# A change to a kernel

A Trainium2 kernel in raw Bass. Each change is traced through the code before it is run; then its result is given, and at the end why.

## The inputs

The reference program's inputs, by name, type and shape:

~~~text
x: float32 [64, 64, 256]
ctx_1024: float32 [64, 64, 128]
g_xattn: float32 [1]
g_ffn: float32 [1]
L0_xattn_Wq: float32 [256, 256]
L0_xattn_bq: float32 [256]
L0_xattn_Wk: float32 [128, 256]
L0_xattn_bk: float32 [256]
L0_xattn_Wv: float32 [128, 256]
L0_xattn_bv: float32 [256]
L0_xattn_Wkv_dca: float32 [128, 512]
L0_xattn_bkv_dca: float32 [512]
L0_xattn_qn_w: float32 [16]
L0_xattn_qn_b: float32 [16]
L0_xattn_kn_w: float32 [16]
L0_xattn_kn_b: float32 [16]
L0_xattn_kn_dca_w: float32 [16]
L0_xattn_kn_dca_b: float32 [16]
L0_xattn_Wo: float32 [256, 256]
L0_xattn_bo: float32 [256]
L0_ffn_gate_weight: float32 [8, 256]
L0_ffn_w_gate: float32 [8, 176, 256]
L0_ffn_w_up: float32 [8, 176, 256]
L0_ffn_w_down: float32 [8, 256, 176]
L0_ffn_sw_gate: float32 [352, 256]
L0_ffn_sw_up: float32 [352, 256]
L0_ffn_sw_down: float32 [256, 352]
~~~

## The kernel

This version passes the check below. Parts that the changes do not touch are left out, as marked.

~~~python
from contextlib import ExitStack
import concourse.bass as bass
from concourse import mybir
ALU = mybir.AluOpType
ACT = mybir.ActivationFunctionType
AX = mybir.AxisListType
F32 = mybir.dt.float32
F32R = mybir.dt.float32r
I32 = mybir.dt.int32
P = 128
def gated_cross_attention_and_moe(nc, a, out):
    T, D = a["x"].shape
    W = D + 2
    NS = 64
    NQ = T // NS
    NM, ND = 48, 16
    NK = NM + ND
    HD = 16
    H = D // HD
    NT = T // P
    DC = D // P
    G = P // 32
    LATE = 8
    NX = 8
    EARLY = 4
    NG = 8
    SCALE = float(HD) ** -0.5
    RSQRT_SEED = 0x5F3759DF
    E = a["gateT"].shape[1]
    EBITS = (E - 1).bit_length()
    F = 176
    FS = 2 * F
    NE = (2 * T + E * (P - 1)) // P
    NE += -NE % 8
    CUTS = {"sh": [(k, min(k + P, FS)) for k in range(0, FS, P)], "ex": [(k, min(k + P, F)) for k in range(0, F, P)]}
    CUTS["late"] = CUTS["sh"]
    with ExitStack() as ctx:
        def sb(name, shape, dt=F32):
            return ctx.enter_context(nc.sbuf_tensor(name, shape, dt))
        def pb(name, shape, dt=F32):
            return ctx.enter_context(nc.psum_tensor(name, shape, dt))
        def sem(name):
            return ctx.enter_context(nc.semaphore(name))
        ident = sb("ident", [P, P])
        proj = [sb(f"proj_{n}", [P, 8, D], F32R) for n in "hl"]
        WQ, WKM, WVM, WKD, WVD, WO = 0, 2, 3, 4, 5, 6
        rows_r = sb("rows_r", [64, 4 * D], F32R)
        masks_r = sb("masks_r", [64, P], F32R)
        vecs = sb("vecs", [P, 6])
        gates = sb("gates", [P, 2])
        tg = sb("tg", [P, 2])
        par_mask = sb("par_mask", [P, 2])
# ... lines 53 to 58 left out
        WALL = a["w_all"].shape[1]
        PIECE = 384
        NPIECE = WALL // PIECE
# ... lines 62 to 67 left out
        gu, dn, sgu, sdn = views
        assert at == WALL and WALL % PIECE == 0 and NPIECE <= NT
        yTs = [sb(f"yT_{n}", [P, 2, 2, 2, NK], F32R) for n in "hl"]
        xTs = [sb(f"xT_{n}", [P, 2, DC, P], F32R) for n in "hl"]
        hTs = [sb(f"hT_{n}", [P, 2, 3, P], F32R) for n in "hl"]
        idx = sb("idx", [P, NX, 2], mybir.dt.uint32)
        dest = sb("dest", [P, 4, 1], mybir.dt.uint32)
        c15 = sb("c15", [P, 2 * H + 1])
        pad_row = sb("pad_row", [P, W])
        X = sb("X", [P, NT, D])
# ... lines 78 to 84 left out
        ARENA = 10 * 1024 + 992
        arena = sb("arena", [P, ARENA])
        used = [0]
        def take(*shape, dt=F32):
            n = 1
            for d in shape:
                n *= d
            at, used[0] = used[0], used[0] + n
            assert used[0] <= ARENA
            ap = arena[:, at:at + n]
            if dt != F32:
                ap = ap.bitcast(dt)
            names = "abcde"[:len(shape)]
            return ap.rearrange("p (" + " ".join(names) + ") -> p " + " ".join(names),
                                **dict(zip(names, shape))) if len(shape) > 1 else ap
        y_in = take(2, P)
        stage = take(2, PIECE)
        xn = take(2, D)
        sq = take(2 * D)
        NV = 2 * H + 1
        var = take(2, NV)
        hv = take(2, NV)
        seed = take(2, NV, dt=I32)
        ya = take(2, NV)
        yt = take(2, NV)
# ... lines 110 to 113 left out
        S = take(2, G, 4, NK)
# ... lines 115 to 117 left out
        PT = take(G, DC, P)
# ... lines 119 to 130 left out
        x2_row = take(NX, W)
        x2 = x2_row[:, :, 0:D]
        rows_in = take(4, W)
        y_sb = take(4, D)
        assert used[0] >= g_end
        rank_off = take(4)
        pad_off = take(4)
        token_e1 = take(NT, 2)
        tri = take(P)
        ones = take(P)
        j_idx = take(NE)
        place_value = take(NE)
        lg = take(NT, E)
        oh1 = take(NT, E)
        oh2 = take(NT, E)
        both = take(NT, E)
        pfx = take(NT, E)
        cumA = take(NT, E)
        cumB = take(NT, E)
        cand = take(NT, E)
        r1 = take(NT)
        r2 = take(NT)
        w1 = take(NT)
        w2 = take(NT)
        wsum = take(NT)
        pos1f = take(NT)
        pos2f = take(NT)
        pos1 = take(NT, dt=I32)
        pos2 = take(NT, dt=I32)
        tiles_f = take(E)
        tiles_i = take(E, dt=I32)
        endA = take(E)
        endB = take(E)
        start = take(E)
        ge_end = take(NE, E)
        te_f = take(NE)
        te8 = take(NE // 8)
        te = take(NE // 8, dt=I32)
        pS = pb("pS", [P, G, 512])
        p_sc = pS[:, :, 0:256]
        p_pt = pS[:, :, 256:512]
        pQK = pb("pQK", [P, 512])
        pV = pb("pV", [P, 512])
        p_v = pV[:, 0:D]
        p_logits = pV[:, 256:256 + NT * E]
        pT = pb("pT", [P, 2, DC, P])
        p_x = pT[:, 0].rearrange("p c n -> p (c n)")
        pCO = pb("pCO", [P, 512])
        p_c = pCO[:, 0:256].rearrange("p (c n) -> p c n", c=DC)
        p_o = pCO[:, 256:512]
        s_w, s_k = sem("weights_loaded"), sem("constants_loaded")
        s_x = [sem(f"x_loaded{n}") for n in range(4)]
        s_id = sem("identity_made")
        s_ws = [sem(f"staged{n}") for n in range(2)]
        s_high, s_split = sem("weights_high"), sem("weights_split")
        s_yz, s_yh = sem("y_zeros"), sem("y_high")
# ... lines 187 to 192 left out
        s_rx, s_rs_, s_oh, s_cnt = sem("router_exp_in"), sem("router_step"), sem("choices_ready"), sem("counts_ready")
        s_re, s_pos, s_te = sem("router_exp"), sem("positions_ready"), sem("tile_experts_ready")
        s_sc1 = [sem(f"rows_scattered{n}") for n in range(NX)]
        s_xs = [sem(f"expert_rows_loaded{n}") for n in range(4)]
        s_ys = [sem(f"expert_rows_stored{n}") for n in range(4)]
        s_g = [sem(f"outputs_loaded{n}") for n in range(NG)]
        s_second, s_dest = sem("rank_known"), sem("destination_ready")
        s_idx = sem("places_copied")
        s_cmb, s_o1 = sem("combined"), sem("first_added")
        s_os = [sem(f"tile_stored{n}") for n in range(NG)]
        ffn = {k: {n: sem(f"{k}_{n}") for n in
                   ("x", "xt", "xh", "xl", "gu", "silu", "h", "ht", "hh", "hl", "y", "yd")} for k in ("sh", "ex", "late")}
        s_yl = [sem(f"y_loaded{n}") for n in range(2)]
        s_y = sem("y_spread")
# ... lines 207 to 226 left out
        def ge(eng, s, value):
            if not isinstance(value, int) or value > 0:
                eng.wait_ge(s, value)
        def settle(eng):
            eng.sem_inc(s_passed[eng], 1)
        def over_tiles(eng, step, n=NT, unroll=2, low=0, ahead=2, behind=1):
            first = max(unroll, -(-behind // unroll) * unroll)
            rounds = max(0, (n - ahead - first) // unroll)
            for i in range(low, min(first, n + max(behind, 2))):
                step(i, i % unroll)
            if rounds:
                with eng.Fori(first // unroll, first // unroll + rounds) as r:
                    for b in range(unroll):
                        step(r * unroll + b, b)
            for i in range(first + rounds * unroll, n + max(behind, 2)):
                step(i, i % unroll)
        def over_attention(eng, step):
            over_tiles(eng, step, NT, 4, -3, 4, behind=5)
        def passes(t, b, each, ring=4):
            return (t // ring) * each if isinstance(t, int) else (t - b) * (each // ring)
        def at_tile(ap, t, width=1):
            return ap[:, t * width:(t + 1) * width] if isinstance(t, int) else ap[:, bass.ds(t * width, width)]
        def real(t, n=NT):
            return not isinstance(t, int) or 0 <= t < n
        def heads(ap):
            return ap.rearrange("p (h d) -> p h d", d=HD)
        xs = nc.dram_tensor("rows_by_expert", [NE * P, W], F32, kind="Internal").ap()
        ys = nc.dram_tensor("outputs_by_token", [2 * T + 4 * P, D], F32, kind="Internal").ap()
        def row_tile(dram, t):
            return dram[t * P:(t + 1) * P] if isinstance(t, int) else dram[bass.ts(t, P)]
        bank = [pS[:, 0, :], pS[:, 1, :], pS[:, 2, :], pS[:, 3, :], pQK[:], pV[:],
                pT[:].rearrange("p a c n -> p (a c n)"), pCO[:]]
        def gate_up(k, b):
            if k != "ex":
                return bank[2 * b][:, 0:FS], bank[2 * b + 1][:, 0:FS]
            return bank[2 * b][:, 0:F], bank[2 * b][:, F:2 * F]
        p_xT, p_hT, p_y = bank[4], bank[5], bank[6]
        def with_more(step, after):
            def more(i, b):
                step(i, b)
                for f in after.get(i, ()) if isinstance(i, int) else ():
                    f()
            return more
        def ffn_pe(pe, k, n, after={}):
            U = 8
# ... lines 272 to 277 left out
            def load_expert(t, tb):
                if tb == 0:
                    r = t // 8
                    pe.reg_load(eight, te[0:1, r:r + 1] if isinstance(t, int) else te[0:1, bass.ds(r, 1)])
                pe.reg_alu(regs[tb % 4], eight, EBITS * tb, ALU.logical_shift_right)
                pe.reg_alu(regs[tb % 4], regs[tb % 4], (1 << EBITS) - 1, ALU.bitwise_and)
            def products(dst, pairs):
                last = len(pairs) - 1
                for m, ((xh, xl), (wh, wl)) in enumerate(pairs):
                    pe.matmul(dst, xh, wl, start=(m == 0), stop=False)
                    pe.matmul(dst, xl, wh, start=False, stop=False)
                    r = pe.matmul(dst, xh, wh, start=False, stop=(m == last))
                return r
            def step(i, b):
                b2, o = b % 2, 1 - b % 2
                def transpose_x(t, tb):
                    if k != "ex":
                        pe.wait_ge(s["x"], t + 1)
                        src = x2[:, tb, :] if k == "sh" else x2_late[:, tb % 4, :]
                    else:
                        r = tb % 4
                        pe.wait_ge(s_xs[r], passes(t, r, 16) + 16)
                        src = rows_in[:, r, :]
                    ge(pe, s["xl"], t)
                    for c in range(DC):
                        m = pe.transpose(p_xT[:, c * P:(c + 1) * P], src[:, c * P:(c + 1) * P], ident[:])
                    m.then_inc(s["xt"], 1)
                if isinstance(i, int) and i == 0:
                    transpose_x(0, 0)
                    if k == "ex":
# ... lines 308 to 310 left out
                if real(i - 1, n):
                    pe.wait_ge(s["h"], i)
                    ge(pe, s["hl"], i - 1)
                    for m, (k0, k1) in enumerate(cuts):
                        r = pe.transpose(p_hT[0:k1 - k0, m * P:(m + 1) * P], hid[:, o, k0:k1], ident[:])
                    r.then_inc(s["ht"], 1)
                if real(i, n):
# ... lines 318 to 320 left out
                    if k != "ex":
                        for m, dst in enumerate(gate_up(k, b2)):
                            r = products(dst, [(x[c], [w[:, c, m * FS:(m + 1) * FS] for w in sgu]) for c in range(DC)])
                    else:
                        e = pe.snap(regs[b % 4], min_val=0, max_val=E - 1)
                        cols = bass.ds(e * (2 * F), 2 * F)
                        r = products(bank[2 * b2][:, 0:2 * F], [(x[c], [w[:, c, cols] for w in gu]) for c in range(DC)])
                    r.then_inc(s["gu"], 1)
                if k == "ex" and real(i + 1, n):
                    load_expert(i + 1, (b + 1) % 8)
                if real(i - 2, n):
                    t = i - 2
                    pe.wait_ge(s["hl"], t + 1)
                    ge(pe, s["yd"], t)
                    h = [(hTs[0][0:k1 - k0, b2, m, :], hTs[1][0:k1 - k0, b2, m, :]) for m, (k0, k1) in enumerate(cuts)]
                    if k != "ex":
                        w = [[w[0:k1 - k0, m, :] for w in sdn] for m, (k0, k1) in enumerate(cuts)]
                    else:
                        e = pe.snap(regs[(b - 2) % 4], min_val=0, max_val=E - 1)
                        w = [[w[0:k1 - k0, m, bass.ds(e * D, D)] for w in dn] for m, (k0, k1) in enumerate(cuts)]
                    products(p_y[:, 0:D], list(zip(h, w))).then_inc(s["y"], 1)
            over_tiles(pe, with_more(step, after), n, U)
        def ffn_act(act, k, n):
            s, cuts = ffn[k], CUTS[k]
            def high_x(t, b):
                act.wait_ge(s["xt"], t + 1)
                ge(act, s["gu"], t - 1)
                act.activation(xTs[0][:, b].rearrange("p c n -> p (c n)"), p_xT[:, 0:D], ACT.Copy).then_inc(s["xh"], 1)
            def step(i, b):
                e, o = b % 2, 1 - b % 2
                if isinstance(i, int) and i == 0:
                    high_x(0, 0)
                if real(i + 1, n):
                    high_x(i + 1, o)
                if real(i - 1, n):
                    act.wait_ge(s["ht"], i)
                    ge(act, s["y"], i - 2)
                    for m, (k0, k1) in enumerate(cuts):
                        r = act.activation(hTs[0][0:k1 - k0, o, m, :], p_hT[0:k1 - k0, m * P:(m + 1) * P], ACT.Copy)
                    r.then_inc(s["hh"], 1)
                if real(i, n):
                    act.wait_ge(s["gu"], i + 1)
                    ge(act, s["h"], i - 1)
                    act.activation(sg[:, e, 0:cuts[-1][1]], gate_up(k, e)[0], ACT.Silu).then_inc(s["silu"], 1)
                if k == "ex" and real(i - 2, n):
                    act.wait_ge(s["y"], i - 1)
                    r = (b - 2) % 4
                    ge(act, s_ys[r], passes(i - 2, r, 16))
                    act.activation(y_sb[:, r, :], p_y[:, 0:D], ACT.Copy).then_inc(s["yd"], 1)
            over_tiles(act, step, n, 4)
        def ffn_dve(dve, k, n, make_x, after={}, makes=None):
            U = NX if k == "sh" else 4
            s, cuts = ffn[k], CUTS[k]
            def rest_x(t, b):
                dve.wait_ge(s["xh"], t + 1)
                ge(dve, s["gu"], t - 1)
                dve.tensor_tensor(xTs[1][:, b].rearrange("p c n -> p (c n)"), p_xT[:, 0:D],
                                  xTs[0][:, b].rearrange("p c n -> p (c n)").bitcast(F32), ALU.subtract).then_inc(s["xl"], 1)
            def step(i, b):
                e, o = b % 2, 1 - b % 2
                if isinstance(i, int) and i == 0:
                    if make_x:
                        for t in range(3):
                            make_x(t, t)
                    rest_x(0, 0)
                if real(i + 1, n):
                    rest_x(i + 1, o)
                if real(i - 1, n):
                    dve.wait_ge(s["hh"], i)
                    ge(dve, s["y"], i - 2)
                    for m, (k0, k1) in enumerate(cuts):
                        r = dve.tensor_tensor(hTs[1][0:k1 - k0, o, m, :], p_hT[0:k1 - k0, m * P:(m + 1) * P],
                                              hTs[0][0:k1 - k0, o, m, :].bitcast(F32), ALU.subtract)
                    r.then_inc(s["hl"], 1)
                if real(i, n):
                    dve.wait_ge(s["silu"], i + 1)
                    ge(dve, s["ht"], i - 1)
                    w = cuts[-1][1]
                    dve.tensor_tensor(hid[:, e, 0:w], sg[:, e, 0:w], gate_up(k, e)[1], ALU.mult).then_inc(s["h"], 1)
                if make_x and real(i + 3, makes or n):
                    make_x(i + 3, (b + 3) % U)
                if k == "ex" and real(i, n):
                    dve.wait_ge(s_xs[b], passes(i, b, 16) + 16)
                    dve.tensor_scalar(rank_off[:, b:b + 1], rows_in[:, b, D + 1:W], at_tile(te_f, i), 1.0,
                                      ALU.not_equal, ALU.mult).then_inc(s_second, 1)
                    dve.tensor_scalar(pad_off[:, b:b + 1], rows_in[:, b, D + 1:W], -1.0, float(P * b),
                                      ALU.is_equal, ALU.mult).then_inc(s_second, 1)
                    dve.wait_ge(s_second, 2 * i + 2)
                    ge(dve, s_ys[b], passes(i, b, 16))
                    dve.scalar_tensor_tensor(out=dest[:, b, :], in0=rank_off[:, b:b + 1], scalar=rows_in[:, b, D:D + 1],
                                             in1=pad_off[:, b:b + 1], op0=ALU.add, op1=ALU.add).then_inc(s_dest, 1)
                if k != "ex" and real(i - 2, n):
                    t = i - 2 if k == "sh" else i - 2 + NT - LATE
                    dve.wait_ge(s["y"], i - 1)
                    dve.scalar_tensor_tensor(out=X[:, t, :], in0=p_y[:, 0:D], scalar=tg[:, 1:2], in1=X[:, t, :],
                                             op0=ALU.mult, op1=ALU.add).then_inc(s["yd"], 1)
            over_tiles(dve, with_more(step, after), n, U, ahead=3)
        def router(dve):
            count = [0]
            p_counts = bank[7].rearrange("p (n t e) -> p n t e", n=2, e=E)
            sums = {}
            def done(ins):
                count[0] += 1
                ins.then_inc(s_rs_, 1)
                dve.wait_ge(s_rs_, count[0])
            def over_e(v):
                return v.unsqueeze(2).broadcast_to([P, NT, E])
            def over_t(v):
                return v.unsqueeze(1).broadcast_to([P, NT, E])
            def exponents():
                dve.wait_ge(s_lg, NT)
                dve.tensor_copy(token_e1[:, :, 0], tok_idx[:])
                p_lg = p_logits.rearrange("p (t e) -> p t e", e=E)
                done(dve.tensor_reduce(r1, p_lg, AX.X, ALU.max))
                dve.tensor_tensor(lg, p_lg, over_e(r1), ALU.subtract).then_inc(s_rx, 1)
            def choose():
                dve.wait_ge(s_re, 1)
                done(dve.tensor_reduce(r1, lg, AX.X, ALU.add))
                done(dve.reciprocal(r1, r1))
                done(dve.tensor_tensor(lg, lg, over_e(r1), ALU.mult))
                e1 = token_e1[:, :, 1]
                for w, oh, e in ((w1, oh1, e1), (w2, oh2, r2)):
                    done(dve.tensor_reduce(w, lg, AX.X, ALU.max))
                    done(dve.tensor_tensor(cand, lg, over_e(w), ALU.is_lt))
                    done(dve.scalar_tensor_tensor(out=cand, in0=cand, scalar=float(E), in1=over_t(e_idx[:]), op0=ALU.mult, op1=ALU.add))
                    done(dve.tensor_reduce(e, cand, AX.X, ALU.min))
                    done(dve.tensor_tensor(oh, over_t(e_idx[:]), over_e(e), ALU.is_equal))
                    if w is w1:
                        done(dve.scalar_tensor_tensor(out=lg, in0=oh, scalar=-2.0, in1=lg, op0=ALU.mult, op1=ALU.add))
                dve.tensor_tensor(both, oh1, oh2, ALU.add).then_inc(s_oh, 1)
                dve.tensor_scalar(x2_row[:, 0:EARLY, D:W], token_e1[:, 0:EARLY, :], 1.0, None, ALU.mult)
            def weights():
                done(dve.tensor_tensor(wsum, w1, w2, ALU.add))
                done(dve.tensor_scalar(wsum, wsum, 1e-20, None, ALU.add))
                done(dve.reciprocal(wsum, wsum))
                done(dve.tensor_tensor(w1, w1, wsum, ALU.mult))
                done(dve.tensor_tensor(w2, w2, wsum, ALU.mult))
            def prefix():
                dve.wait_ge(s_cnt, 1)
                done(dve.tensor_copy(cumA, p_counts[:, 1]))
                src, dst, d = cumA, cumB, 1
                while d < NT:
                    done(dve.tensor_copy(dst[:, 0:d, :], src[:, 0:d, :]))
                    done(dve.tensor_tensor(dst[:, d:NT, :], src[:, d:NT, :], src[:, 0:NT - d, :], ALU.add))
                    src, dst, d = dst, src, 2 * d
                done(dve.tensor_tensor(pfx, src, p_counts[:, 0], ALU.add))
                done(dve.tensor_tensor(pfx, pfx, p_counts[:, 1], ALU.subtract))
                sums["tiles"] = src
            def starts():
                src = sums["tiles"]
                done(dve.tensor_scalar(tiles_f, src[:, NT - 1, :], float(P - 1), None, ALU.add))
                done(dve.tensor_copy(tiles_i, tiles_f))
                done(dve.tensor_scalar(tiles_i, tiles_i, 7, None, ALU.arith_shift_right))
                done(dve.tensor_copy(tiles_f, tiles_i))
                done(dve.tensor_copy(endA, tiles_f))
                a_, b_, d = endA, endB, 1
                while d < E:
                    done(dve.tensor_copy(b_[:, 0:d], a_[:, 0:d]))
                    done(dve.tensor_tensor(b_[:, d:E], a_[:, d:E], a_[:, 0:E - d], ALU.add))
                    a_, b_, d = b_, a_, 2 * d
                done(dve.tensor_tensor(start, a_, tiles_f, ALU.subtract))
                done(dve.tensor_scalar(start, start, float(P), None, ALU.mult))
                done(dve.tensor_tensor(pfx, pfx, over_t(start), ALU.add))
                sums["ends"] = a_
            def positions():
                for oh, pf, pos in ((oh1, pos1f, pos1), (oh2, pos2f, pos2)):
                    done(dve.tensor_tensor(cand, oh, pfx, ALU.mult))
                    done(dve.tensor_reduce(pf, cand, AX.X, ALU.add))
                    if pf is pos1f:
                        done(dve.tensor_copy(pos, pf))
                    else:
                        dve.tensor_copy(pos, pf).then_inc(s_pos, 1)
            def tile_experts():
                dve.wait_ge(s_tri, 4 * 16)
                a_ = sums["ends"]
                done(dve.tensor_tensor(ge_end, j_idx.unsqueeze(2).broadcast_to([P, NE, E]),
                                       a_.unsqueeze(1).broadcast_to([P, NE, E]), ALU.is_ge))
                done(dve.tensor_reduce(te_f, ge_end, AX.X, ALU.add))
                done(dve.tensor_scalar(te_f, te_f, float(E - 1), None, ALU.min))
                done(dve.tensor_tensor(ge_end[:, :, 0], te_f, place_value, ALU.mult))
                done(dve.tensor_reduce(te8, ge_end[:, :, 0].rearrange("p (r m) -> p r m", m=8), AX.X, ALU.add))
                dve.tensor_copy(te, te8).then_inc(s_te, 1)
            return exponents, choose, prefix, starts, positions, weights, tile_experts
        N_W, N_K = 9 * 16, 4 * 16
        Q = NT // 4
        @block.sync
        def _(sp):
            def load_y(t, b):
                if real(t):
                    ge(sp, s_y, t - 1)
                    src = a["ctxT"][:, bass.ts(t, P)] if not isinstance(t, int) else a["ctxT"][:, t * P:(t + 1) * P]
                    sp.dma_start(y_in[:, b, :], src).then_inc(s_yl[b], 16)
            for dst, src in (
                (w_in[:, WQ:WQ + DC], a["wq"].rearrange("(c p) n -> p c n", p=P)),
                (w_in[:, WKM:WKM + 4], a["wkv"].rearrange("w p n -> p w n")),
                (rows, a["rows"]), (vecs[:], a["vecs"]), (par_mask[:], a["par_mask"]), (row_masks, a["row_masks"]),
                (w_in[:, WO:WO + DC], a["wo"].rearrange("(c p) n -> p c n", p=P)),
                (gates[:, 0:1], a["g_xattn"].rearrange("(a n) -> a n", a=1).partition_broadcast(P)),
                (gates[:, 1:2], a["g_ffn"].rearrange("(a n) -> a n", a=1).partition_broadcast(P)),
# ... lines 520 to 531 left out
            def attention_io(i, b):
# ... lines 533 to 536 left out
                if real(i - 2):
                    t = i - 2
                    sp.wait_ge(s_res, t + 1)
                    sp.dma_start(X[:, t, :] if isinstance(t, int) else X[:, bass.ds(t, 1), :].rearrange("p a d -> p (a d)"),
                                 xm[:, b % 2, :]).then_inc(s_xw[b % 2], 16)
                if isinstance(i, int) and i == 2:
                    sp.wait_ge(s_zero, 2)
                    sp.wait_ge(s_k, N_K)
# ... lines 545 to 550 left out
            def load_rows(j, b):
                if real(j, NE):
                    ge(sp, ffn["ex"]["xt"], j - 3)
                    ge(sp, s_dest, j - 3)
                    sp.dma_start(rows_in[:, b, :], row_tile(xs, j)).then_inc(s_xs[b], 16)
            def expert_io(i, b):
                load_rows(i + 3, (b + 3) % 4)
            for done in s_sc1:
                sp.wait_ge(done, NT // NX * 32)
            for j in range(3):
                load_rows(j, j)
            over_tiles(sp, expert_io, NE, 4, ahead=3)
            def load_outputs(t, b):
                if real(t):
                    ge(sp, s_os[b], passes(t, b, 16, NG))
                    both_ranks = ys[0:2 * T, :].rearrange("(t r) d -> t (r d)", r=2)
                    sp.dma_start(g[:, b].rearrange("p r d -> p (r d)"), row_tile(both_ranks, t)).then_inc(s_g[b], 16)
            def store_out(t, b):
                if real(t):
                    sp.wait_ge(s_cmb, t + 1)
                    sp.dma_start(row_tile(out, t), g[:, b, 1, :]).then_inc(s_os[b], 16)
            AHEAD = NG - 2
            def combine_io(i, b):
                load_outputs(i + AHEAD, (b + AHEAD) % NG)
                store_out(i, b)
            for done in s_ys:
                sp.wait_ge(done, NE // 4 * 16)
            for t in range(AHEAD):
                load_outputs(t, t)
            over_tiles(sp, combine_io, unroll=NG, ahead=AHEAD)
            for done in s_os:
                sp.wait_ge(done, NT // NG * 16)
        @block.gpsimd
        def _(pool):
# ... lines 585 to 595 left out
            def spread_y(t, b):
                ge(pool, s_yl[b], (t - b) * 8 + 16 if not isinstance(t, int) else (t // 2 + 1) * 16)
                ge(pool, s_proj, t - 1)
                settle(pool)
                yi = y_in[:, b, :].rearrange("p (s k) -> p s k", s=2)
                for n, (k0, k1) in enumerate(((0, NM), (NM, NK))):
                    m = pool.tensor_copy(yTs[0][:, b, n, :, k0:k1], yi[:, :, k0:k1])
                m.then_inc(s_yh, 1)
                pool.wait_ge(s_yh, t + 1)
                for n, (k0, k1) in enumerate(((0, NM), (NM, NK))):
                    m = pool.tensor_tensor(yTs[1][:, b, n, :, k0:k1], yi[:, :, k0:k1],
                                           yTs[0][:, b, n, :, k0:k1].bitcast(F32), ALU.subtract)
                m.then_inc(s_y, 1)
            def newton(t, b):
# ... lines 610 to 612 left out
                for n in range(3):
                    src = y0 if n == 0 else ya[:, b, :]
                    if n:
                        pool.wait_ge(s_nw, chain + 4 * n)
# ... lines 617 to 622 left out
                    if n == 0:
                        ge(pool, s_qk, min(t - 1, NT) if isinstance(t, int) else t - 1)
                        ge(pool, s_n2, t - 6)
                    pool.tensor_tensor(ya[:, b, :], src, yt[:, b, :], ALU.mult).then_inc(s_nw, 1)
                pool.wait_ge(s_nw, chain + 12)
                pool.sem_inc(s_rs, 1)
            def normalise(t, b):
                pool.wait_ge(s_rd, t + 1)
                for n, (k0, k1) in enumerate(((0, NM), (NM, NK))):
                    p = S[:, b, :, :, k0:k1].rearrange("p g c k -> p (g c) k")
                    r = den[:, b, n, :].unsqueeze(2).broadcast_to([P, H, k1 - k0])
                    pool.tensor_tensor(p, p, r, ALU.mult).then_inc(s_nm, 1)
            def step(i, b):
                even, odd = b % 2, (b + 1) % 2
                if real(i + 3):
                    spread_y(i + 3, odd)
                if real(i + 2, NT + 5):
                    newton(i + 2, even)
                if real(i):
                    normalise(i, even)
                if real(i, NPIECE):
                    pool.wait_ge(s_high, i + 1)
                    settle(pool)
                    pool.tensor_tensor(at_tile(w_all[1], i, PIECE), stage[:, even, :],
                                       at_tile(w_all[0], i, PIECE).bitcast(F32), ALU.subtract).then_inc(s_split, 1)
            over_attention(pool, step)
            pool.wait_ge(s_zf, 16)
            pool.wait_ge(s_pos, 1)
            def places(i, b):
                for n, pos in enumerate((pos1, pos2)):
                    m = pool.tensor_copy(idx[:, b, n:n + 1], pos[:, i:i + 1] if isinstance(i, int) else pos[:, bass.ds(i, 1)])
                m.then_inc(s_idx, 1)
                return [bass.IndirectOffsetOnAxis(ap=idx[:, b, n:n + 1], axis=0) for n in range(2)]
            def scatter(i, b):
                if real(i):
                    ge(pool, s_sc1[b], passes(i, b, 32, NX))
                    settle(pool)
                    to = places(i, b)
                    pool.wait_ge(s_idx, i + 1)
                    pool.wait_ge(ffn["sh"]["x"], i + 1)
                    settle(pool)
                    for n in range(2):
                        pool.indirect_dma_start(xs, to[n], x2_row[:, b, :], None).then_inc(s_sc1[b], 16)
            over_tiles(pool, scatter, unroll=NX)
            def scatter_back(i, b):
                if real(i, NE):
                    pool.wait_ge(s_dest, i + 1)
                    pool.wait_ge(ffn["ex"]["yd"], i + 1)
                    settle(pool)
                    to = bass.IndirectOffsetOnAxis(ap=dest[:, b, 0:1], axis=0)
                    pool.indirect_dma_start(ys, to, y_sb[:, b, :], None).then_inc(s_ys[b], 16)
            over_tiles(pool, scatter_back, NE, 4)
        @block.scalar
        def _(act):
            act.wait_ge(s_w, N_W)
            act.activation(masks_r[:], row_masks, ACT.Copy)
            act.wait_ge(s_cen, 1)
            act.wait_ge(s_zero, 2)
            act.activation(rows_r[0:4, :], rows, ACT.Copy).then_inc(s_rh, 1)
# ... lines 682 to 684 left out
            act.activation(rstd1[:, 0:Q], rstd1[:, 0:Q], ACT.Sqrt).then_inc(s_rt, 1)
            def step(i, b):
                even, odd = b % 2, (b + 1) % 2
                if real(i + 2):
# ... lines 689 to 702 left out
                if real(i + 1):
# ... lines 704 to 708 left out
                    for par in range(2):
                        for n, (k0, k1) in enumerate(((0, NM), (NM, NK))):
                            m = act.activation(
                                kT[:, odd, :, par, :, k0:k1],
# ... lines 713 to 720 left out
                if real(i, NPIECE):
                    n = (i - even) * 8 + 16 if not isinstance(i, int) else (i // 2 + 1) * 16
                    act.wait_ge(s_ws[even], n)
                    settle(act)
                    act.activation(at_tile(w_all[0], i, PIECE), stage[:, even, :], ACT.Copy).then_inc(s_high, 1)
                if real(i + 3) or real(i - 4):
                    if real(i - 4):
                        act.wait_ge(s_t2, i - 3)
# ... lines 729 to 748 left out
            def attention(i, b):
                step(i, b)
                if isinstance(i, int) and i == -1:
                    act.wait_ge(s_st, 2)
                    act.activation(rstd1[:, Q:NT], rstd1[:, Q:NT], ACT.Sqrt).then_inc(s_rt, 1)
                    act.activation(tg[:], gates[:], ACT.Tanh).then_inc(s_tg, 1)
            over_attention(act, attention)
            act.wait_ge(s_rx, 1)
            act.activation(lg, lg, ACT.Exp).then_inc(s_re, 1)
            ffn_act(act, "sh", NT - LATE)
            ffn_act(act, "ex", NE)
            ffn_act(act, "late", LATE)
        @block.tensor
        def _(pe):
            def parts(dst, pairs, bias=None):
                for m, ((xh, xl), (wh, wl)) in enumerate(pairs):
                    pe.matmul(dst, xh, wl, start=(m == 0), stop=False)
                    pe.matmul(dst, xl, wh, start=False, stop=False)
                    pe.matmul(dst, xh, wh, start=False, stop=False)
                return pe.matmul(dst, masks_r[:], rows_r[:, bias * D:(bias + 1) * D], start=False, stop=True)
            def project(t, b):
                pe.wait_ge(s_xl, t + 1)
                pe.wait_ge(s_y, t + 1)
                ge(pe, s_raw, t)
                w = lambda n: [p[:, n, :] for p in proj]
                x = [[p[:, b, c, :] for p in xTs] for c in range(DC)]
                y = [[p[:, b, n].rearrange("p s k -> p (s k)") for p in yTs] for n in range(2)]
                parts(pQK[:, 0:D], [(x[c], w(WQ + c)) for c in range(DC)], 0)
                parts(pQK[:, D:2 * D], [(y[0], w(WKM)), (y[1], w(WKD))], 1).then_inc(s_pqk, 1)
            def project_v(t, b):
                ge(pe, s_vev, t)
                y = [[p[:, b, n].rearrange("p s k -> p (s k)") for p in yTs] for n in range(2)]
                parts(p_v, [(y[n], [p[:, w, :] for p in proj]) for n, w in enumerate((WVM, WVD))], 2).then_inc(s_proj, 1)
            def step(i, b):
                even, odd = b % 2, (b + 1) % 2
                if real(i):
# ... lines 785 to 861 left out
            def counts():
                pe.wait_ge(s_oh, 1)
                pe.wait_ge(s_tri, 4 * 16)
                flat = both.rearrange("p t e -> p (t e)")
                pe.matmul(bank[7][:, 0:NT * E], tri, flat, start=True, stop=True)
                pe.matmul(bank[7][:, NT * E:2 * NT * E], ones, flat, start=True, stop=True).then_inc(s_cnt, 1)
# ... lines 868 to 872 left out
        def _(dve):
# ... lines 874 to 888 left out
            def ln1_stats(n):
                dve.wait_ge(s_x[n], 16)
                for t in range(n * Q, (n + 1) * Q):
                    m = dve.bn_stats(st1[:, t, :], X[:, t, :])
                m.then_inc(s_bn, 1)
                dve.wait_ge(s_bn, n + 1)
                for t in range(n * Q, (n + 1) * Q):
                    m = dve.bn_aggr(mv1[:, t, :], st1[:, t, :])
                m.then_inc(s_mv, 1)
            def ln1_var(k0, k1):
                dve.tensor_scalar(rstd1[:, k0:k1], mv1[:, k0:k1, 1], 1e-5, None, ALU.add).then_inc(s_st, 1)
# ... lines 900 to 912 left out
            def norm_x(t, b):
                ge(dve, s_tx, t - 1)
                dve.tensor_scalar(xn[:, b, :], X[:, t, :], mv1[:, t, 0:1], at_tile(rstd1, t),
                                  ALU.subtract, ALU.mult).then_inc(s_xn, 1)
            def variances(t, b):
# ... lines 918 to 932 left out
                dve.tensor_scalar(seed[:, b, :], seed[:, b, :], -0.5, float(RSQRT_SEED), ALU.mult, ALU.add).then_inc(s_var, 1)
            def step(i, b):
                even, odd = b % 2, (b + 1) % 2
                if real(i):
                    dve.wait_ge(s_sc, i + 1)
                    ge(dve, s_pt, i - 1)
                    sc = p_sc.rearrange("p g (c k) -> p g c k", k=NK)
                    for n, (k0, k1) in enumerate(((0, NM), (NM, NK))):
                        dve.tensor_reduce(mx[:, even, n], sc[:, :, :, k0:k1], AX.X, ALU.max).then_inc(s_max, 1)
                    for n, (k0, k1) in enumerate(((0, NM), (NM, NK))):
                        dve.wait_ge(s_max, 2 * i + 1 + n)
                        dve.tensor_tensor(S[:, even, :, :, k0:k1], sc[:, :, :, k0:k1],
# ... lines 945 to 960 left out
                if real(i - 4):
# ... lines 962 to 965 left out
                    ge(dve, s_t2, t)
                    dve.tensor_scalar(rstd2[:, t:t + 1] if isinstance(t, int) else rstd2[:, bass.ds(t, 1)],
                                      ya[:, odd, 2 * H:], 1.0, None, ALU.mult)
                    dve.tensor_scalar(x2a, X[:, t, :], mv2[:, t, 0:1], ya[:, odd, 2 * H:],
                                      ALU.subtract, ALU.mult).then_inc(s_n2, 1)
                if real(i):
                    dve.wait_ge(s_ex, i + 1)
                    ge(dve, s_nm, 2 * (i - 1))
                    for n, (k0, k1) in enumerate(((0, NM), (NM, NK))):
                        dve.tensor_reduce(den[:, even, n, :], S[:, even, :, :, k0:k1].rearrange("p g c k -> p (g c) k"), AX.X,
                                          ALU.add).then_inc(s_sum, 1)
# ... lines 977 to 980 left out
                if real(i - 2):
                    t = i - 2
                    dve.wait_ge(s_res, t + 1)
                    dve.bn_stats(st2[:, even, :], xm[:, even, :]).then_inc(s_b2, 1)
                if real(i - 1) or real(i - 2):
                    if real(i - 2):
                        dve.wait_ge(s_b2, i - 1)
# ... lines 988 to 1003 left out
            def attention(i, b):
                step(i, b)
                if isinstance(i, int) and i < 0:
                    ln1_stats(i + 4)
                if isinstance(i, int) and i == -1:
                    dve.wait_ge(s_mv, 4)
                    ln1_var(Q, NT)
                if isinstance(i, int) and i == 0:
                    dve.wait_ge(s_rt, 2)
                    dve.reciprocal(rstd1[:, Q:NT], rstd1[:, Q:NT]).then_inc(s_r1, 1)
                    dve.wait_ge(s_r1, 2)
                    dve.wait_ge(s_tg, 1)
            over_attention(dve, attention)
            dve.wait_ge(s_k, N_K)
            def norm_2(i, b, x2=x2):
                return dve.tensor_scalar(x2[:, b, :], X[:, i, :], mv2[:, i, 0:1],
                                         rstd2[:, i:i + 1] if isinstance(i, int) else rstd2[:, bass.ds(i, 1)],
                                         ALU.subtract, ALU.mult)
            def x2_again(i, b):
                ge(dve, ffn["sh"]["xt"], i - NX + 1)
                ge(dve, s_sc1[b], passes(i, b, 32, NX))
                m = norm_2(i, b)
                if not isinstance(i, int) or i >= EARLY:
                    m = dve.tensor_scalar(x2_row[:, b, D:W], token_e1[:, i, :], 1.0, None, ALU.mult)
                m.then_inc(ffn["sh"]["x"], 1)
            exponents, choose, prefix, starts, positions, weights, tile_experts = router(dve)
            exponents()
            ffn_dve(dve, "sh", NT - LATE, x2_again, makes=NT,
                    after={0: [choose], 1: [prefix], 2: [starts], 3: [positions], 4: [weights], 6: [tile_experts]})
            for i in range(NT - LATE + 5, NT):
                x2_again(i, i % NX)
            ffn_dve(dve, "ex", NE, None)
            dve.tensor_scalar(w1, w1, tg[:, 1:2], None, ALU.mult).then_inc(s_o1, 1)
            dve.tensor_scalar(w2, w2, tg[:, 1:2], None, ALU.mult).then_inc(s_o1, 1)
            dve.wait_ge(s_o1, 2)
            def combine(i, b):
                if real(i):
                    dve.wait_ge(s_g[b], passes(i, b, 16, NG) + 16)
                    dve.scalar_tensor_tensor(out=g[:, b, 0, :], in0=g[:, b, 0, :], scalar=at_tile(w1, i), in1=X[:, i, :],
                                             op0=ALU.mult, op1=ALU.add).then_inc(s_o1, 1)
                    dve.wait_ge(s_o1, i + 3)
                    dve.scalar_tensor_tensor(out=g[:, b, 1, :], in0=g[:, b, 1, :], scalar=at_tile(w2, i), in1=g[:, b, 0, :],
                                             op0=ALU.mult, op1=ALU.add).then_inc(s_cmb, 1)
            def x2_of_late(t, b):
                ge(dve, ffn["late"]["xt"], t - 3)
                norm_2(t + NT - LATE, b, x2_late).then_inc(ffn["late"]["x"], 1)
            each = (NT - LATE) // LATE
            ffn_dve(dve, "late", LATE, x2_of_late,
                    after={n: [lambda t=t: combine(t, t % NG) for t in range(n * each, (n + 1) * each)] for n in range(LATE)})
            for t in range(NT - LATE, NT):
                combine(t, t % NG)
def layout(np, i):
    f = lambda n: np.asarray(i[n])
    T, D = 4096, 256
    HD = 16
    wkv = np.concatenate([f("L0_xattn_Wk"), f("L0_xattn_Wv")], axis=1).reshape(128, 16, 2, HD)
    bkv = np.concatenate([f("L0_xattn_bk"), f("L0_xattn_bv")]).reshape(16, 2, HD)
# ... lines 1061 to 1073 left out
    vec = [np.tile(f("L0_xattn_" + n), 8) for n in ("qn_w", "qn_b", "kn_w", "kn_b", "kn_dca_w", "kn_dca_b")]
    par = (np.arange(128) // HD % 2)
    def lay(w):
        k = w.shape[0]
        w = np.concatenate([w, np.zeros((-k % 128,) + w.shape[1:], w.dtype)])
        return np.ascontiguousarray(w.reshape(-1, 128, *w.shape[1:]).swapaxes(0, 1)).reshape(128, -1)
    w_all = np.concatenate([
        lay(np.concatenate([f("L0_ffn_w_gate"), f("L0_ffn_w_up")], axis=1).transpose(2, 0, 1)),
# ... lines 1082 to 1084 left out
    return {
# ... lines 1086 to 1094 left out
        "e_idx": np.tile(np.arange(8, dtype=np.float32), (128, 1)),
        "place_value": np.tile(8.0 ** (np.arange(72) % 8), (128, 1)).astype(np.float32),
        "tok_idx": 2 * np.arange(T, dtype=np.float32).reshape(32, 128).T,
        "pad": np.stack([2 * T - 1 + np.arange(128), np.full(128, -1)], axis=1).astype(np.float32),
        "j_idx": np.tile(np.arange(72, dtype=np.float32), (128, 1)),
    }
def kernel(**inputs):
# ... lines 1102 to 1106 left out
    for name, array in layout(_np, inputs).items():
        array = _np.ascontiguousarray(array)
        arrays[f"in_{name}_dram"] = array
        aps[name] = nc.dram_tensor(f"in_{name}_dram", array.shape, mybir.dt.from_np(array.dtype), kind="ExternalInput").ap()
    out = nc.dram_tensor("out_dram", (4096, 256), F32, kind="ExternalOutput").ap()
    gated_cross_attention_and_moe(nc, aps, out)
    r = _run(nc, [arrays], core_ids=[0])
    return r.results[0]["out_dram"].reshape(64, 64, 256)
~~~

## The check

Each version is built for the chip and then run in the instruction-level simulator with its race detector on. The run must end, and the outputs must be finite and agree with the reference within bounds. A version can fail by a data race, a semaphore race, a deadlock, NaN or inf, wrong values, a read of memory that it has not written, or a refusal by the build. The simulator fills memory that was never written with NaN and refuses most reads of bytes that still belong to an earlier tile.

## Change 1, to the kernel above

~~~diff
--- before.py
+++ after.py
@@ -20,8 +20,9 @@
     NT = T // P
     DC = D // P
     G = P // 32
-    LATE = 8
+    LATE = 4
     NX = 8
+    AHEAD_X = 6
     EARLY = 4
     NG = 8
     SCALE = float(HD) ** -0.5
@@ -155,8 +156,7 @@
         wsum = take(NT)
         pos1f = take(NT)
         pos2f = take(NT)
-        pos1 = take(NT, dt=I32)
-        pos2 = take(NT, dt=I32)
+        pos = take(NT, 2, dt=I32)
         tiles_f = take(E)
         tiles_i = take(E, dt=I32)
         endA = take(E)
@@ -370,7 +370,10 @@
             over_tiles(act, step, n, 4)
         def ffn_dve(dve, k, n, make_x, after={}, makes=None):
             U = NX if k == "sh" else 4
+            A = AHEAD_X if k == "sh" else 3
             s, cuts = ffn[k], CUTS[k]
+            def goal(i):
+                return min(i + A, max(i + 3, 2 * i - 1)) if i >= 0 else 2
             def rest_x(t, b):
                 dve.wait_ge(s["xh"], t + 1)
                 ge(dve, s["gu"], t - 1)
@@ -397,8 +400,10 @@
                     ge(dve, s["ht"], i - 1)
                     w = cuts[-1][1]
                     dve.tensor_tensor(hid[:, e, 0:w], sg[:, e, 0:w], gate_up(k, e)[1], ALU.mult).then_inc(s["h"], 1)
-                if make_x and real(i + 3, makes or n):
-                    make_x(i + 3, (b + 3) % U)
+                if make_x:
+                    for t in range(goal(i - 1) + 1, goal(i) + 1) if isinstance(i, int) else (i + A,):
+                        if real(t, makes or n):
+                            make_x(t, (b + A) % U if not isinstance(t, int) else t % U)
                 if k == "ex" and real(i, n):
                     dve.wait_ge(s_xs[b], passes(i, b, 16) + 16)
                     dve.tensor_scalar(rank_off[:, b:b + 1], rows_in[:, b, D + 1:W], at_tile(te_f, i), 1.0,
@@ -414,7 +419,7 @@
                     dve.wait_ge(s["y"], i - 1)
                     dve.scalar_tensor_tensor(out=X[:, t, :], in0=p_y[:, 0:D], scalar=tg[:, 1:2], in1=X[:, t, :],
                                              op0=ALU.mult, op1=ALU.add).then_inc(s["yd"], 1)
-            over_tiles(dve, with_more(step, after), n, U, ahead=3)
+            over_tiles(dve, with_more(step, after), n, U, ahead=A)
         def router(dve):
             count = [0]
             p_counts = bank[7].rearrange("p (n t e) -> p n t e", n=2, e=E)
@@ -483,13 +488,11 @@
                 done(dve.tensor_tensor(pfx, pfx, over_t(start), ALU.add))
                 sums["ends"] = a_
             def positions():
-                for oh, pf, pos in ((oh1, pos1f, pos1), (oh2, pos2f, pos2)):
+                for oh, pf in ((oh1, pos1f), (oh2, pos2f)):
                     done(dve.tensor_tensor(cand, oh, pfx, ALU.mult))
                     done(dve.tensor_reduce(pf, cand, AX.X, ALU.add))
-                    if pf is pos1f:
-                        done(dve.tensor_copy(pos, pf))
-                    else:
-                        dve.tensor_copy(pos, pf).then_inc(s_pos, 1)
+                dve.tensor_copy(pos[:, :, 0], pos1f)
+                dve.tensor_copy(pos[:, :, 1], pos2f).then_inc(s_pos, 1)
             def tile_experts():
                 dve.wait_ge(s_tri, 4 * 16)
                 a_ = sums["ends"]
@@ -649,9 +652,7 @@
             pool.wait_ge(s_zf, 16)
             pool.wait_ge(s_pos, 1)
             def places(i, b):
-                for n, pos in enumerate((pos1, pos2)):
-                    m = pool.tensor_copy(idx[:, b, n:n + 1], pos[:, i:i + 1] if isinstance(i, int) else pos[:, bass.ds(i, 1)])
-                m.then_inc(s_idx, 1)
+                pool.tensor_copy(idx[:, b, :], pos[:, i, :]).then_inc(s_idx, 1)
                 return [bass.IndirectOffsetOnAxis(ap=idx[:, b, n:n + 1], axis=0) for n in range(2)]
             def scatter(i, b):
                 if real(i):
@@ -1030,7 +1031,7 @@
             exponents()
             ffn_dve(dve, "sh", NT - LATE, x2_again, makes=NT,
                     after={0: [choose], 1: [prefix], 2: [starts], 3: [positions], 4: [weights], 6: [tile_experts]})
-            for i in range(NT - LATE + 5, NT):
+            for i in range(NT - LATE + 2 + AHEAD_X, NT):
                 x2_again(i, i % NX)
             ffn_dve(dve, "ex", NE, None)
             dve.tensor_scalar(w1, w1, tg[:, 1:2], None, ALU.mult).then_inc(s_o1, 1)
~~~

### Trace

1. The diff, hunk by hunk.
- `LATE` goes 8 to 4 and `AHEAD_X = 6` is new. With T = 4096, NT = 32: "sh" runs 28 tiles, "late" 4, `each` = 28 // 4 = 7.
- `pos1`, `pos2` become one `pos = take(NT, 2, dt=I32)`, 64 words either way.
- `ffn_dve` gains `A` (6 for "sh", else 3) and `goal`.
- The `make_x` schedule touches `x2_row` slots, `x2_late` slots, `ffn["sh"]["x"]`, `ffn["sh"]["xt"]`, `s_sc1`, `X`, `token_e1`.
- `over_tiles(..., ahead=A)` enters the `Fori` bounds on DVE.
- `positions` writes `pos`; one `done` (`s_rs_`) goes.
- `places` becomes one Pool copy into `idx`, on `s_idx`.
- The trailing `x2_again` loop starts at 28 + 2 + 6 = 36.

2. Which tiles does "sh" make on DVE? `goal`: i=0: min(6,3)=3; 1: 4; 2: 5; 3: min(9,6)=6; 4: min(10,7)=7; 5: min(11,9)=9; 6: min(12,11)=11; 7: min(13,13)=13; after that i+6. Step 0 makes 0..2 at its start, then 3. Steps 1 to 4 make 4, 5, 6, 7; step 5 makes 8, 9; step 6 makes 10, 11; step 7 makes 12, 13. `over_tiles`: first = 8, rounds = (28-6-8)//8 = 1, so the `Fori` covers i = 8..15 and makes 14..21 in slot (b+6)%8; tile 14 goes to slot 6 = 14%8. Static steps 16..29 follow: goal(15)=21, step 16 makes 22, step 25 makes 31, later ones fail `real(t, 32)`. `range(36, 32)` is empty. All 32 tiles are made once, in order, so `s["x"]` counts t+1 correctly.

3. Do tiles 4 and up read `token_e1` after it is written? `choose` runs after step 0 and writes column 1 with `done`; tile 4 is made in step 1. Tiles 0..3 get their two extra columns from the last line of `choose`, matching `EARLY = 4`, unchanged.

4. Can the wait on `s_sc1` deadlock? Tile 8 waits `ge(dve, s_sc1[0], 32)`, needing the scatter of tile 0, which needs `s_pos`. `positions` runs after step 3; tile 8 is made in step 5, as before. Tile t needs scatter t-8, which needs `x` ≥ t-7, `s_zf` and `s_pos`. Scatter t waits on `s_sc1[b]` of scatter t-8, already issued. No cycle through Pool.

5. Can the wait on `xt` deadlock? `ge(dve, ffn["sh"]["xt"], i - NX + 1)`: tile t needs the transpose of tile t-8. At step i, t ≤ i+6 needs the transpose of tile i-2. The same step has already run `rest_x(i + 1, o)`, which waits `xh` ≥ i+2, itself behind `xt` ≥ i+2. The wait is met. Last trip: tile 31 needs `xt` ≥ 24, and PE reaches 28. The slot overwrite is thereby ordered after both readers, PE by `xt` and the scatter by `s_sc1`.

6. Does `norm_2` read `X[:, t]` before the residual update overwrites it? Step i updates tile i-2 after `s["y"]`, which chains back through PE to `x` of that tile. Tiles 28..31 are updated only in "late", after both their `norm_2` reads; the update waits on `y`, which follows `late x`. Tiles 24..27 are now updated in "sh" steps 26..29 (t = i-2, real for 28).

7. The "late" pass: n = 4, U = 4, A = 3. `goal(i)` = min(i+3, ...) = i+3. rounds = max(0, (4-3-4)//4) = 0. The first loop runs 0..3, the second 4..5. Tiles 0..2 are made at step 0's start, tile 3 in step 0, slot 3; `ge(xt, t - 3)` is skipped for values ≤ 0. Updates at steps 2..5 hit X tiles 28..31. On ACT: first = 4, rounds 0, steps 0..5. On PE: U = 8, `range(0, min(8, 6))` gives 0..5 and `range(8, 6)` is empty. For "sh" on ACT: rounds = (28-2-4)//4 = 5, i = 4..23, static 24..29; on PE rounds = (28-2-8)//8 = 2, i = 8..23, in-loop i+1 ≤ 24 is real. The PE calls themselves (lines 868 to 872) and `x2_late` are left out.

8. `combine` order: after steps 0..3 come tiles 0..6, 7..13, 14..20, 21..27, then 28..31. The order is ascending, so `wait_ge(s_o1, i + 3)` holds. `load_outputs(t)` for t ≥ 8 waits on store t-8, which waits `s_cmb` ≥ t-7; SP issues load i+6 before store i, needing store i-2, already issued. No cycle. Do combines of tiles 0..27 read X after its "sh" update? Those updates ran before all of "ex", and DVE's waits on `s_g` follow the expert stores; tile 27's update increments `sh yd` to 28, and DVE in "ex" waits on its own later `s_second` increments. The Trainium skill's page "PSUM — Partial Sum Buffer" states that the VectorE queue is strict FIFO. Tile 31 is updated in step 5 and combined three combines later, behind a `s_o1` self-wait; tile 28 was updated in step 2, with `y` waits and later updates in between. Old structure had the same distance, and the intervening `s_o1` waits close it.

9. `positions`: does the new first copy read `pos1f` safely? `done(dve.tensor_reduce(pf, ...))` waits on completion for both `pos1f` and `pos2f`. The two copies write interleaved words of `pos`, 4-byte elements, disjoint. The first copy carries no increment; the second carries `s_pos`. Is the first covered when Pool passes `wait_ge(s_pos, 1)`? Both are DVE datapath instructions in one FIFO, and the increment sits on the later engine instruction, so it fires after the earlier one has gone through the pipe. The removed `done` only lowers `count`, which is computed, not a constant.

10. `places`: `pos[:, i, :]` is [P, 2] int32 into `idx[:, b, :]`, [P, 2] uint32, both SBUF, legal for Pool. The scatter loop has rounds = (32-2-8)//8 = 2, so i is a register value for 8..23. Indexing a middle dimension with a register value appears in `X[:, t, :]` inside DVE's attention `Fori`, so the form exists; on Pool the old code used `bass.ds`. How the builder lowers it for Pool the Trainium skill does not say, and a small refusal risk stays. One increment per tile matches `wait_ge(s_idx, i + 1)`; the overwrite of `idx` slot b follows `ge(pool, s_sc1[b], ...)`.

11. Arena: the size is unchanged, and `pos` takes the old place of `pos1` and `pos2`; later offsets do not move.

12. Weighing. No deadlock, count error or unwritten read was found in the printed lines. The riskiest new access is Pool's read of `pos[:, :, 0]`, written by a copy without its own increment, closed by `dve.tensor_copy(pos[:, :, 1], pos2f).then_inc(s_pos, 1)` with `pool.wait_ge(s_pos, 1)`. Residual risks are the register index in `places` and unseen lines that depend on `LATE`. The forecast is a pass.

Verdict before the run: it passes the check (chance of passing: 77 in 100).

### Result

The version passed the check.

## Why change 1 passed

A near version deadlocked:

~~~text
DeadlockException: Deadlock detected!
simulate(): machine quiescent with 35 timeline(s) still parked — deadlock:
  core 0 I-1555: parked on SemWait { wait: SyncWait { sync_type: semaphore, id: 129, ant_name: Some("positions_ready"), wait_mode: sem_ge_imm, wait_value: Some(1), wait_reg: None }, receive_overhead_ns: 8 }
  core 0 I-254: parked on SemWait { wait: SyncWait { sync_type: semaphore, id: 131, ant_name: Some("rows_scattered0"), wait_mode: sem_ge_imm, wait_value: Some(128), wait_reg: None }, receive_overhead_ns: 0 }
[cut]
~~~

From that version to this one:

~~~diff
--- before.py
+++ after.py
@@ -24,5 +24,5 @@
     NX = 8
     AHEAD_X = 6
-    EARLY = AHEAD_X + 1
+    EARLY = 4
     NG = 8
     SCALE = float(HD) ** -0.5
@@ -373,4 +373,6 @@
             A = AHEAD_X if k == "sh" else 3
             s, cuts = ffn[k], CUTS[k]
+            def goal(i):
+                return min(i + A, max(i + 3, 2 * i - 1)) if i >= 0 else 2
             def rest_x(t, b):
                 dve.wait_ge(s["xh"], t + 1)
@@ -382,5 +384,5 @@
                 if isinstance(i, int) and i == 0:
                     if make_x:
-                        for t in range(A):
+                        for t in range(3):
                             make_x(t, t)
                     rest_x(0, 0)
@@ -399,6 +401,8 @@
                     w = cuts[-1][1]
                     dve.tensor_tensor(hid[:, e, 0:w], sg[:, e, 0:w], gate_up(k, e)[1], ALU.mult).then_inc(s["h"], 1)
-                if make_x and real(i + A, makes or n):
-                    make_x(i + A, (b + A) % U)
+                if make_x:
+                    for t in range(goal(i - 1) + 1, goal(i) + 1) if isinstance(i, int) else (i + A,):
+                        if real(t, makes or n):
+                            make_x(t, (b + A) % U if not isinstance(t, int) else t % U)
                 if k == "ex" and real(i, n):
                     dve.wait_ge(s_xs[b], passes(i, b, 16) + 16)
~~~

The risk was the deeper lookahead, `AHEAD_X = 6`, against the ring of `NX = 8` slots. The rule comes from the code: DVE may not make tile 8 or later before it has run `positions`. In `x2_again`, tile 8 reuses slot 0 and waits `ge(dve, s_sc1[b], passes(i, b, 32, NX))` for 32, the scatter of tile 0. Pool starts that scatter only after `pool.wait_ge(s_pos, 1)`, and `s_pos` is raised by DVE itself, after step 3 (`3: [positions]`).

`goal` keeps this right. `min(i + A, max(i + 3, 2 * i - 1))` gives 3, 4, 5, 6, 7, 9, 11, 13 for i = 0 to 7, so tile 8 is first made in step 5. From step 7 the goal is i + 6, which is what the `Fori` body makes.

The near version called `make_x(i + A, (b + A) % U)` from step 0, so step 2 made tile 8, ahead of `positions`. Its message fits: I-1555 is parked on "positions_ready" for 1, and I-254 on "rows_scattered0" for 128, which equals `NT // NX * 32`, SP's wait. DVE's own wait for 32 is not in the printed part of the message; it follows from `x2_again`. The original kernel was protected by its lookahead of 3, which also made tile 8 in step 5. Nothing was run on a chip.

The trace in hindsight. Step 4 decided it, on step 2's table of `goal`: tile 8 waits on `s_sc1[0]` in step 5, after `positions`. Step 8 counts the new order rightly: tile 28 is updated in step 2 and tile 31 in step 5, with combines 28, 29, 30 between that update and tile 31's combine. It is false in "Old structure had the same distance": with `LATE = 8` tile 31 was updated in step 9 and seven combines, 24..30, lay between. Step 7 rested on left-out lines: the PE calls and `x2_late`. The result settles step 10's doubt, since `pos[:, i, :]` with a register index built for Pool, and shows the checker accepts step 9's copy without its own increment; on a chip, not run.

To carry over. When a lookahead into a ring of slots is deepened, find the first step that reuses a slot and check that the signal which frees that slot does not depend, directly or through another engine's wait, on a signal raised later in the same engine's instruction stream.
